# A change to a kernel

A Trainium2 kernel in Tile for eight cores. Each change is traced through the code before it is run; then its result is given, and at the end why.

## The inputs

From the reference program:

~~~python
kernel_name = 'mk_adaln_d1_jaxref_r4_4d9074'
~~~

The reference program's inputs, by name, type and shape, before any split over the cores:

~~~text
L0_attn_x: bfloat16 [4, 1024, 256]
L0_attn_Wq: bfloat16 [256, 256]
L0_attn_Wv: bfloat16 [256, 256]
L0_attn_Wo: bfloat16 [256, 256]
L0_attn_Wg: bfloat16 [256, 256]
L0_attn_beta: bfloat16 [16]
L0_attn_ln_gamma: bfloat16 [256]
L0_attn_ln_beta: bfloat16 [256]
L0_ffn_Wg: bfloat16 [256, 8]
L0_ffn_bg: bfloat16 [8]
L0_ffn_W1: bfloat16 [8, 256, 1024]
L0_ffn_b1: bfloat16 [8, 1024]
L0_ffn_W2: bfloat16 [8, 1024, 256]
L0_ffn_b2: bfloat16 [8, 256]
L0_c: bfloat16 [4, 256]
L0_wmod: bfloat16 [256, 1536]
~~~

## The kernel

This version passes the check below. Parts that the changes do not touch are left out, as marked.

~~~python
import numpy as np
import concourse.bass as bass
from concourse import mybir
from concourse.kernels.custom_comms.operand import get_peer_info
from concourse.libnrt import PhysicalAddress, logical_to_physical_core_id
BF = mybir.dt.bfloat16
F32 = mybir.dt.float32
I32 = mybir.dt.int32
U32 = mybir.dt.uint32
I16 = mybir.dt.int16
ALU = mybir.AluOpType
ACT = mybir.ActivationFunctionType
AX = mybir.AxisListType
D = 256
NT = 4
E = 8
FF = 1024
N0 = 160
NR = N0 - 128
BS = 64
NOV = 3
NBX = 12
W = E * N0
BIG = 512.0
CAP = 1229.0
GROUPS = [list(range(8))]
PIECES = ((0,), (1,), (2,), (3,))
def _rank_pa(arm, r):
    phys = logical_to_physical_core_id(arm.logical - arm.logical % 8 + r, arm.node_id_4)
    return PhysicalAddress.from_phys(phys, node_id=arm.node_id_4)
def input_shard_spec():
    return {
        "L0_attn_x": (("core_a", "core_b"), None, None),
        "L0_c": (("core_a", "core_b"), None),
    }
def _consts():
# ... lines 37 to 46 left out
    for c in range(8):
# ... lines 48 to 50 left out
        for r in range(8):
            core[c, r, 32:160] = 1.0 if r < c else 0.0
    small = np.zeros((128, 32), np.float32)
    small[:, 0:8] = np.arange(8)
# ... lines 55 to 59 left out
def kernel(tc, ins, outs):
    nc = tc.nc
    V, S, G, T = nc.vector, nc.scalar, nc.gpsimd, nc.tensor
# ... lines 63 to 67 left out
    half = nc.sync.snap(pid % 2)
    from contextlib import ExitStack
    with ExitStack() as st:
        cp = st.enter_context(tc.tile_pool(name="const", bufs=1))
        wp = st.enter_context(tc.tile_pool(name="work", bufs=3))
        sta = ExitStack()
        ap = sta.enter_context(tc.tile_pool(name="att", bufs=1))
        ps = sta.enter_context(tc.tile_pool(name="ps", bufs=5, space=bass.MemoryType.PSUM))
        pwarm = sta.enter_context(tc.tile_pool(name="pwarm", bufs=1, space=bass.MemoryType.PSUM))
        psm = sta.enter_context(tc.tile_pool(name="psm", bufs=1, space=bass.MemoryType.PSUM))
        cnt_i = [0]
        cur = [cp]
        def sb(shape, dt=F32, name=None, pool=None):
            pool = pool or cur[0]
            cnt_i[0] += 1
            return pool.tile(shape, dt, name=(name or "t") + str(cnt_i[0]))
        def pst(shape, dt=F32):
            cnt_i[0] += 1
            return ps.tile(shape, dt, tag="g", name="g" + str(cnt_i[0]))
# ... lines 87 to 93 left out
        wz_ps = pwarm.tile([128, 512], F32, name="wz_ps")
        def fill(n):
            for _ in range(n):
                T.matmul(wz_ps[:], lhsT=wz[:, 0:128], rhs=wz[:], start=True, stop=True)
        x_prev = sb([128, NT, D], BF, "xp")
        nc.scalar.dma_start(out=x_prev[:], in_=x_in[0, 0:512, :].rearrange("(i p) d -> p i d", p=128))
# ... lines 100 to 146 left out
        w1 = sb([128, E, 2, FF], BF, "w1")
        w2 = sb([128, E, 8, D], BF, "w2")
        def wload(e):
            nc.sync.dma_start(out=w1[:, e], in_=ins["L0_ffn_W1"][e].rearrange("(k p) f -> p k f", p=128))
            nc.sync.dma_start(out=w2[:, e], in_=ins["L0_ffn_W2"][e].rearrange("(k p) f -> p k f", p=128))
        for e in range(4):
            wload(e)
# ... lines 154 to 156 left out
        G.memset(onecol[:], 1.0 / 256)
        def rstd_of(var_ap, n, floor=False):
            ve = sb([128, n], F32, "ve")
            if floor:
                V.tensor_scalar(out=ve[:], in0=var_ap, scalar1=0.0, scalar2=1e-5, op0=ALU.max, op1=ALU.add)
            else:
                V.tensor_scalar(out=ve[:], in0=var_ap, scalar1=1e-5, scalar2=None, op0=ALU.add)
            r = sb([128, n], F32, "rs")
            G.tensor_tensor(out=r[:], in0=ve[:], in1=mhalf[:, 0:n], op=ALU.pow)
            return r
        def rstd_ms(e2, m, n):
            msq = sb([128, n], F32, "msq")
            V.tensor_tensor(out=msq[:], in0=m, in1=m, op=ALU.mult)
            var = sb([128, n], F32, "var")
            V.tensor_tensor(out=var[:], in0=e2, in1=msq[:], op=ALU.subtract)
            return rstd_of(var[:], n, True)
        def tanh(out, in_, scale):
            S.activation(out=out, in_=in_, func=ACT.Tanh, scale=scale)
        cur[0] = ap
        ET = mybir.EngineType
        man = st.enter_context(ExitStack())
        man.enter_context(tc.manual_schedule(engines={ET.DVE, ET.Activation, ET.Pool, ET.PE}))
        def affine(out, in_, a_, b_, eng=V):
            eng.tensor_scalar(out=out, in0=in_, scalar1=a_, scalar2=b_, op0=ALU.mult, op1=ALU.add)
# ... lines 181 to 192 left out
        def psums(i):
            S.activation(out=junk[:], in_=x_prev[:, i, :], func=ACT.Copy, scale=1.0 / 256, accum_out=xps[:, 0, i : i + 1])
            S.activation(out=junk[:], in_=x_prev[:, i, :], func=ACT.Square, scale=1.0 / 16, accum_out=xps[:, 1, i : i + 1])
        fill(9)
        psums(0)
        stt = sb([128, NT, 6], F32, "st")
        mv = sb([128, NT, 2], F32, "mv")
        r1 = {}
# ... lines 201 to 209 left out
        wt_ps = psm.tile([128, NT, 16], BF, name="wt_ps", tag="sm2")
# ... lines 211 to 217 left out
        mc_ps = psm.tile([128, 32], F32, name="mc_ps", tag="sm")
        for j in range(2):
            T.matmul(mc_ps[:, 12 + j : 13 + j], lhsT=sel16[:, j * 128 : (j + 1) * 128], rhs=lam16[:], start=True, stop=True)
        fill(2)
        def modmm(mc_ps, blks):
            for blk in blks:
                for k in range(2):
                    T.matmul(mc_ps[:, blk : blk + 1], lhsT=wmod[:, k, blk * 128 : (blk + 1) * 128], rhs=sc[:, k : k + 1], start=(k == 0), stop=(k == 1))
# ... lines 226 to 234 left out
        def wtrans(nm):
            wT[nm] = sb([128, 2, D], BF, nm + "T")
            wtp[nm] = pst([128, 2, D], BF)
            for k in range(2):
                for m in range(2):
                    T.transpose(wtp[nm][:, k, m * 128 : (m + 1) * 128], wnat[nm][:, m, k * 128 : (k + 1) * 128], ident)
        def wevac(nm, eng=S):
            if eng is S:
                S.copy(out=wT[nm][:], in_=wtp[nm][:])
            else:
                V.tensor_copy(out=wT[nm][:], in_=wtp[nm][:])
        fill(1)
# ... lines 247 to 258 left out
        def norm(xs_, i, out, r, nm, eng):
            if eng is V:
                V.tensor_scalar(out=out[:, i, :], in0=xs_[:, i, :], scalar1=r, scalar2=nm, op0=ALU.mult, op1=ALU.add)
            else:
                S.activation(out=out[:, i, :], in_=xs_[:, i, :], func=ACT.Identity, scale=r, bias=nm)
        def nmr1(h_):
            t = slice(2 * h_, 2 * h_ + 2)
            V.scalar_tensor_tensor(out=nmr[:, t], in0=mv[:, t, 0], scalar=-1.0, in1=r1[h_][:], op0=ALU.mult, op1=ALU.mult)
        def norm1(i, eng):
            norm(x_own, i, xn, r1[i // 2][:, i % 2 : i % 2 + 1], nmr[:, i : i + 1], eng)
# ... lines 269 to 273 left out
        norm1(0, V)
        rp = rstd_of(varp[:], NT, True)
        norm1(1, V)
        nmr1(1)
# ... lines 278 to 289 left out
        hp_ps = psm.tile([128, 32], F32, name="hp_ps", tag="sm2")
        for k in range(2):
            for i in range(NT):
                T.matmul(hp_ps[:, k * 16 : (k + 1) * 16], lhsT=x_prev[:, i, k * 128 : (k + 1) * 128], rhs=wt[:, 1, i, :], start=(k + i == 0), stop=False, skip_group_check=True)
        for k in range(2):
            for i in range(NT):
                T.matmul(hp_ps[:, k * 16 : (k + 1) * 16], lhsT=mones[:], rhs=wt[:, 2, i, :], start=False, stop=(i == NT - 1), skip_group_check=True)
        hp = sb([128, 2, 16], BF, "hp")
        for k in range(2):
            V.scalar_tensor_tensor(out=hp[:, k, :], in0=hp_ps[:, k * 16 : (k + 1) * 16], scalar=ca1[:, k : k + 1], in1=saw[:, k, :], op0=ALU.mult, op1=ALU.add)
        def proj(nm, j):
            o = pst([128, 512])
            for k in range(2):
                T.matmul(o[:], lhsT=wT[nm][:, k, j * 128 : (j + 1) * 128], rhs=hT[:, k, :], start=(k == 0), stop=(k == 1))
            return o
# ... lines 305 to 307 left out
        cv_ps = psm.tile([128, 2, 16], F32, name="cv_ps", tag="sm")
        for j in range(2):
            for k in range(2):
                T.matmul(cv_ps[:, j, :], lhsT=wT["Wv"][:, k, j * 128 : (j + 1) * 128], rhs=hp[:, k, :], start=(k == 0), stop=(k == 1))
        v_ps.append(proj("Wv", 1))
        carry = sb([128, 2], F32, "carry")
        cvm = sb([128, 2, 16], F32, "cvm")
# ... lines 315 to 335 left out
        def scan(j):
            V.tensor_tensor_scan(out=state[:, j, :], data0=lamc[:, j : j + 1].to_broadcast([128, 512]), data1=v_ps[j][:], initial=carry[:, j : j + 1], op0=ALU.mult, op1=ALU.add)
        scan(0)
        scan(1)
        mc2_ps = psm.tile([128, 12], F32, name="mc2_ps", tag="sm")
# ... lines 341 to 346 left out
        S.copy(out=qs[:, 0, :], in_=q_ps[0][:])
        q_ps.append(proj("Wq", 1))
        modmm(mc2_ps, range(6, 10))
        g_ps.append(proj("Wg", 1))
        S.copy(out=qs[:, 1, :], in_=q_ps[1][:])
        tanh(th[:, 1, :], g_ps[1][:], 0.5)
# ... lines 353 to 365 left out
        for k in range(2):
            for j in range(2):
                T.matmul(yc_ps[j][:], lhsT=(cd if k == j else co), rhs=y[:, k, :], start=(k == 0), stop=(k == 1))
        for j in range(2):
            S.activation(out=yc2[:, j, :], in_=yc_ps[j][:], func=ACT.Square)
# ... lines 371 to 376 left out
        def cmm(t_):
            h_, i = divmod(t_, 2)
            if i == 0:
                cps.append(pst([128, 2, D]))
            T.matmul(cps[h_][:, i, :], lhsT=ident, rhs=x_own[:, t_, :], start=(i == 0), stop=False, skip_group_check=True)
            for k in range(2):
                T.matmul(cps[h_][:, i, :], lhsT=gate[:, k, t_ * 128 : (t_ + 1) * 128], rhs=wogb[:, 1, k, :], start=False, stop=(k == 1), skip_group_check=True)
        cmm(0)
        var_ps = psm.tile([128, NT], F32, name="var_ps", tag="sm2")
        for i in range(NT):
            for k in range(2):
                T.matmul(var_ps[:, i : i + 1], lhsT=yc2[:, k, i * 128 : (i + 1) * 128], rhs=onecol[:], start=(k == 0), stop=(k == 1))
        r2 = rstd_of(var_ps[:], NT)
        for t_ in range(1, NT):
            cmm(t_)
        V.tensor_copy(out=csb[:, 0:2, :], in_=cps[0][:])
        S.copy(out=csb[:, 2:4, :], in_=cps[1][:])
        V.tensor_copy(out=mcol[:, 6:10], in_=mc2_ps[:, 6:10])
        V.tensor_scalar(out=mcol[:, 8:10], in0=mcol[:, 8:10], scalar1=1.0, scalar2=None, op0=ALU.add)
        x1 = sb([128, NT, D], F32, "x1", cp)
        xs = sb([128, 2, NT], F32, "xs")
        for h_ in range(2):
            aps.append(pst([128, 2, D]))
            for i in range(2):
                t_ = 2 * h_ + i
                for k in range(2):
                    T.matmul(aps[h_][:, i, :], lhsT=z[:, k, t_ * 128 : (t_ + 1) * 128], rhs=wogb[:, 0, k, :], start=(k == 0), stop=(k == 1))
        mr_ps = pst([128, D])
        for k in range(2):
            T.matmul(mr_ps[:], lhsT=scb[:, k, :], rhs=wmod[:, k, 1280:1536], start=(k == 0), stop=(k == 1))
        fill(8)
        def x1_of(i):
            V.scalar_tensor_tensor(out=x1[:, i, :], in0=aps[i // 2][:, i % 2, :], scalar=r2[:, i : i + 1], in1=csb[:, i, :], op0=ALU.mult, op1=ALU.add, accum_out=xs[:, 0, i : i + 1])
            S.activation(out=junk[:], in_=x1[:, i, :], func=ACT.Square, scale=1.0 / 16, accum_out=xs[:, 1, i : i + 1])
        cur[0] = cp
        b1c = sb([128, E, 8], F32, "b1c")
        b1p = psm.tile([128, 64], BF, name="b1p", tag="sm2")
        T.transpose(b1p[:], b1n[:], ident[0:64, 0:64])
        xn2 = sb([128, NT, D], BF, "xn2")
        h2T = sb([128, 2, 512], BF, "h2T")
        mm2, r3, nm2 = {}, {}, {}
        def ln2_stats(h_):
            t = slice(2 * h_, 2 * h_ + 2)
            mm2[h_] = sb([128, 2], F32, "mm2")
            V.tensor_scalar(out=mm2[h_][:], in0=xs[:, 0, t], scalar1=-1.0 / 256, scalar2=None, op0=ALU.mult)
            r3[h_] = rstd_ms(xs[:, 1, t], mm2[h_][:], 2)
        def ln2_norm(h_, engs):
            nm2[h_] = sb([128, 2], F32, "nm2")
            V.tensor_tensor(out=nm2[h_][:], in0=mm2[h_][:], in1=r3[h_][:], op=ALU.mult)
            for i, eng in enumerate(engs):
                norm(x1, 2 * h_ + i, xn2, r3[h_][:, i : i + 1], nm2[h_][:, i : i + 1], eng)
            tps = [pst([128, 256], BF), pst([128, 256], BF)]
            for i in range(2):
                for k in range(2):
                    T.transpose(tps[k][:, i * 128 : (i + 1) * 128], xn2[:, 2 * h_ + i, k * 128 : (k + 1) * 128], ident)
            return tps
        def ln2_evac(h_, k, tps):
            c = slice(256 * h_, 256 * h_ + 256)
            if k == 0:
                S.activation(out=h2T[:, 0, c], in_=tps[0][:], func=ACT.Identity, scale=cb1[:, 0:1], bias=sbt[:, 0:1])
            else:
                V.tensor_scalar(out=h2T[:, 1, c], in0=tps[1][:], scalar1=cb1[:, 1:2], scalar2=sbt[:, 1:2], op0=ALU.mult, op1=ALU.add)
        lg_ps = {}
        mx = sb([128, NT, 8], F32, "mx")
        mi = sb([128, NT, 8], U32, "mi")
        def lmm(h_):
            lg_ps[h_] = psm.tile([128, 2, E], F32, name="lg_ps", tag=("sm", "sm2")[h_])
            for n in range(2):
                i = 2 * h_ + n
                T.matmul(lg_ps[h_][:, n, :], lhsT=ones, rhs=bg[:], start=(n == 0), stop=False, skip_group_check=True)
                for k in range(2):
                    T.matmul(lg_ps[h_][:, n, :], lhsT=h2T[:, k, i * 128 : (i + 1) * 128], rhs=wr[:, k, :], start=False, stop=(k == 1), skip_group_check=True)
        def top(h_):
            for n in range(2):
                V.max(out=mx[:, 2 * h_ + n, :], in_=lg_ps[h_][:, n, :])
            for n in range(2):
                V.max_index(out=mi[:, 2 * h_ + n, :], in_max=mx[:, 2 * h_ + n, :], in_values=lg_ps[h_][:, n, :])
        for i in range(NT):
            x1_of(i)
        ln2_stats(0)
        ln2_stats(1)
        S.copy(out=b1c[:].rearrange("p e f -> p (e f)"), in_=b1p[:])
        gbx = sb([128, 3, D], F32, "gbx")
        S.copy(out=gbx[:, 0, :], in_=mr_ps[:])
        ta = ln2_norm(0, (V, S))
        ln2_evac(0, 0, ta)
        fill(1)
        tb = ln2_norm(1, (V, V))
        ln2_evac(0, 1, ta)
        lmm(0)
        for k in range(2):
            ln2_evac(1, k, tb)
        fill(1)
        top(0)
        lmm(1)
        fill(3)
        top(1)
        G.tensor_scalar(out=gbx[:, 1, :], in0=gbx[:, 0, :], scalar1=0.0, scalar2=2.0, op0=ALU.is_ge, op1=ALU.mult)
        G.tensor_scalar(out=gbx[:, 1, :], in0=gbx[:, 1, :], scalar1=-1.0, scalar2=None, op0=ALU.add)
        G.tensor_tensor(out=gbx[:, 2, :], in0=gbx[:, 1, :], in1=gbx[:, 0, :], op=ALU.mult)
        G.tensor_scalar(out=gbx[:, 2, :], in0=gbx[:, 2, :], scalar1=0.25, scalar2=None, op0=ALU.max)
        G.tensor_tensor(out=gbx[:, 0, :], in0=gbx[:, 2, :], in1=gbx[:, 1, :], op=ALU.mult)
        gbrow = gbx[:, 0, :]
        oh = sb([128, NT, 2, E], BF, "oh")
        io8 = small[:, 0:8].unsqueeze(1).unsqueeze(1).to_broadcast([128, NT, 2, E])
        V.tensor_tensor(out=oh[:], in0=mi[:, :, 0:2].unsqueeze(3).to_broadcast([128, NT, 2, E]), in1=io8, op=ALU.is_equal)
        sel = sb([128, NT, E], BF, "sel")
        V.tensor_tensor(out=sel[:], in0=oh[:, :, 0, :], in1=oh[:, :, 1, :], op=ALU.add)
        re_ps = psm.tile([128, NT + 1, E], F32, name="re_ps", tag="sm2")
        for i in range(NT):
            for j in range(i + 1):
                T.matmul(re_ps[:, i, :], lhsT=(ranku if j == i else ones), rhs=sel[:, j, :], start=(j == 0), stop=(j == i))
        for j in range(NT):
            T.matmul(re_ps[:, NT, :], lhsT=ones, rhs=sel[:, j, :], start=(j == 0), stop=(j == NT - 1))
        rank = sb([128, NT + 1, E], F32, "rank")
        V.tensor_copy(out=rank[:], in_=re_ps[:])
        n8 = rank[:, NT, :]
        tot_ps = psm.tile([128, 16], F32, name="tot_ps", tag="sm")
        for i in range(NT):
            T.matmul(tot_ps[:], lhsT=ones, rhs=oh[:, i].rearrange("p k e -> p (k e)"), start=(i == 0), stop=(i == NT - 1))
        fill(1)
        tot = sb([128, 16], F32, "tot")
        S.copy(out=tot[:], in_=tot_ps[:])
        S.copy(out=w1[0:1, 4:8, 0, 0:1], in_=tot[0:1, 0:4].rearrange("p (e o) -> p e o", o=1))
        man.close()
        for e in range(4, E):
            wload(e)
        sta.close()
        pacc = st.enter_context(tc.tile_pool(name="pacc", bufs=1, space=bass.MemoryType.PSUM))
        pg = st.enter_context(tc.tile_pool(name="pg", bufs=1, space=bass.MemoryType.PSUM))
        ph = st.enter_context(tc.tile_pool(name="ph", bufs=2, space=bass.MemoryType.PSUM))
        py = st.enter_context(tc.tile_pool(name="py", bufs=2, space=bass.MemoryType.PSUM))
        pq = st.enter_context(tc.tile_pool(name="pq", bufs=1, space=bass.MemoryType.PSUM))
        xgp = st.enter_context(tc.tile_pool(name="xgp", bufs=5))
        htp = st.enter_context(tc.tile_pool(name="htp", bufs=5))
        allc = sb([8, 16], F32, "allc")
        with tc.collective(replica_groups=GROUPS, shared_outs=[allc[:]], sems=1) as cc:
            (recv,) = cc.sems
            inc_ = cc.remote_dma_broadcast_einops(allc[:], tot[0:1, :], remote_sem=recv, repeat="R p f -> S (R p) f")
            cc.wait_inc(recv, inc_, acquire=[allc[:]])
        Ps = {}
        Pr = sb([128, NT, E * NR], BF, "Pr")
        Po = sb([128, NT, (NOV + 1) * BS], BF, "Po")
        hts = {}
        hto = sb([128, 8, (NOV + 1) * BS], BF, "hto")
        def build(e):
            Ps[e] = xgp.tile([128, NT, N0], BF, name="P")
            for i in range(NT):
                eng = G if i == 3 and e > 1 else V
                eng.tensor_scalar(out=Ps[e][:, i, :], in0=iota[:, 0:N0], scalar1=rank[:, i, e : e + 1], scalar2=None, op0=ALU.is_equal)
            G.tensor_copy(out=Pr[:, :, e * NR : (e + 1) * NR], in_=Ps[e][:, :, 128:N0])
        def gather(key, pv, n):
            gp = pg.tile([128, 2, N0], F32, name="gp")
            gk = [gp[:, 0, 0:n], gp[:, 1, 0:n]]
            if key == 0:
                gk[1] = ph.tile([128, 3, N0], F32, name="h_ps")[:, 0, 0:n]
            xg = xgp.tile([128, 2, N0], BF, name="xg")
            for i in range(NT):
                for k in range(2):
                    T.matmul(gk[k], lhsT=xn2[:, i, k * 128 : (k + 1) * 128], rhs=pv(i), start=(i == 0 and (k == 0 or key == 0)), stop=(i == NT - 1), skip_group_check=True)
                    yield
            for k in range(2):
                if key == 0 and k == 1:
                    S.activation(out=xg[:, k, 0:n], in_=gk[k], func=ACT.Identity, scale=cb1[:, k : k + 1], bias=sbt[:, k : k + 1])
                else:
                    V.tensor_scalar(out=xg[:, k, 0:n], in0=gk[k], scalar1=cb1[:, k : k + 1], scalar2=sbt[:, k : k + 1], op0=ALU.mult, op1=ALU.add)
            xgs[key] = xg
        def up(xg, n, w, bias, out):
            for f in range(8):
                if f % 3 == 0:
                    h_ps = ph.tile([128, 3, N0], F32, name="h_ps")
                for k in range(2):
                    T.matmul(h_ps[:, f % 3, 0:n], lhsT=w(k, f), rhs=xg[:, k, 0:n], start=(f % 3 + k == 0), stop=(k == 1), skip_group_check=True)
                S.activation(out=out(f), in_=h_ps[:, f % 3, 0:n], func=ACT.Gelu_apprx_tanh, bias=bias(f))
                yield
        def run(*gens):
            gens = list(gens)
            while gens:
                for g in list(gens):
                    if next(g, 0) == 0:
                        gens.remove(g)
        xgs = {}
        build(0)
        run(gather(0, lambda i: Ps[0][:, i, :], N0))
        build(1)
        nreg = [None]
        ex, inc = sb([128, E], F32, "ex"), sb([128, E], F32, "inc")
        eji = sb([128, NBX + 1], I32, "eji")
        oe = sb([128, NBX, E], F32, "oe")
        w1o = sb([128, NOV, 2, FF], BF, "w1o")
        w2o = sb([128, NOV, 8, D], BF, "w2o")
        rx = sb([128, NT, E], F32, "rx")
        oc = sb([128, NT, NOV + 1], F32, "oc")
        b1o = sb([128, NOV + 1, 8], F32, "b1o")
        def oregs():
            cmpn = sb([128, E, 8], F32, "cmpn")
            V.tensor_tensor(out=cmpn[:], in0=n8.unsqueeze(2).to_broadcast([128, E, 8]), in1=small[:, 8:16].unsqueeze(1).to_broadcast([128, E, 8]), op=ALU.is_gt)
            nb = sb([128, E], F32, "nb")
            V.tensor_reduce(out=nb[:], in_=cmpn[:], op=ALU.add, axis=AX.X)
            V.tensor_tensor_scan(out=inc[:], data0=onesf[:, 0:8], data1=nb[:], initial=0.0, op0=ALU.mult, op1=ALU.add)
            V.tensor_tensor(out=ex[:], in0=inc[:], in1=nb[:], op=ALU.subtract)
            jio = small[:, 16 : 16 + NBX].unsqueeze(2).to_broadcast([128, NBX, E])
            le = sb([128, NBX, E], F32, "le")
            V.tensor_tensor(out=le[:], in0=inc[:].unsqueeze(1).to_broadcast([128, NBX, E]), in1=jio, op=ALU.is_le)
            ej = sb([128, NBX], F32, "ej")
            V.tensor_reduce(out=ej[:], in_=le[:], op=ALU.add, axis=AX.X)
            V.tensor_scalar(out=eji[:, 0:NBX], in0=ej[:], scalar1=7.0, scalar2=None, op0=ALU.min)
            V.tensor_copy(out=eji[:, NBX : NBX + 1], in_=inc[:, 7:8])
            V.tensor_tensor(out=oe[:], in0=ex[:].unsqueeze(1).to_broadcast([128, NBX, E]), in1=jio, op=ALU.is_le)
            V.tensor_tensor(out=oe[:], in0=oe[:], in1=le[:], op=ALU.subtract)
            for j in range(NOV):
                er = nc.sync.value_load(eji[0:1, j : j + 1], min_val=0, max_val=7)
                nc.sync.dma_start(out=w1o[:, j], in_=ins["L0_ffn_W1"][bass.ds(er, 1), :, :].rearrange("o (k p) f -> p (o k) f", p=128))
                nc.sync.dma_start(out=w2o[:, j], in_=ins["L0_ffn_W2"][bass.ds(er, 1), :, :].rearrange("o (k p) f -> p (o k) f", p=128))
            ex64 = sb([128, E], F32, "ex64")
            V.tensor_scalar(out=ex64[:], in0=ex[:], scalar1=64.0, scalar2=None, op0=ALU.mult)
            V.tensor_tensor(out=rx[:], in0=rank[:, 0:NT, :], in1=ex64[:].unsqueeze(1).to_broadcast([128, NT, E]), op=ALU.add)
            nreg[0] = nc.values_load(eji[0:1, NBX : NBX + 1], min_val=0, max_val=NBX)
        def bsl(j):
            j = min(j, NOV)
            return slice(j * BS, (j + 1) * BS)
        def oprep(j, onehot, rows_):
            t1 = wp.tile([128, NT, E], F32, name="t1")
            V.tensor_tensor(out=t1[:], in0=rows_, in1=onehot.unsqueeze(1).to_broadcast([128, NT, E]), op=ALU.mult)
            V.tensor_reduce(out=oc[:, :, j], in_=t1[:], op=ALU.add, axis=AX.X)
            if j < NOV:
                V.tensor_scalar(out=oc[:, :, j], in0=oc[:, :, j], scalar1=-64.0 * j, scalar2=None, op0=ALU.add)
            t2 = wp.tile([128, 8, E], F32, name="t2")
            V.tensor_tensor(out=t2[:], in0=b1c[:].rearrange("p e f -> p f e"), in1=onehot.unsqueeze(1).to_broadcast([128, 8, E]), op=ALU.mult)
            V.tensor_reduce(out=b1o[:, j, :], in_=t2[:], op=ALU.add, axis=AX.X)
            for i in range(NT):
                V.tensor_scalar(out=Po[:, i, bsl(j)], in0=iota[:, N0 : N0 + BS], scalar1=oc[:, i, j : j + 1], scalar2=None, op0=ALU.is_equal)
        acc_ps = pacc.tile([128, NT, D], F32, name="acc_ps", tag="acc")
        Gt = sb([128, NT, E], BF, "Gt")
        b2g = sb([8, D], BF, "b2g")
        G.tensor_tensor(out=b2g[:], in0=b2[:], in1=gbrow[0:8, :], op=ALU.mult)
        def capacity():
            dlt = sb([128, NT], F32, "dlt")
            V.tensor_tensor(out=dlt[:], in0=mx[:, :, 1], in1=mx[:, :, 0], op=ALU.subtract)
            tg = sb([128, NT], F32, "tg")
            tanh(tg[:], dlt[:], 0.5)
            gk = sb([128, NT, 2], F32, "gk")
            V.tensor_scalar(out=gk[:, :, 0], in0=tg[:], scalar1=-0.5, scalar2=0.5, op0=ALU.mult, op1=ALU.add)
            V.tensor_scalar(out=gk[:, :, 1], in0=tg[:], scalar1=0.5, scalar2=0.5, op0=ALU.mult, op1=ALU.add)
            cu_ps = pq.tile([128, NT + 2, 16], F32, name="cu_ps", tag="ct")
            def ohr(i):
                return oh[:, i, :, :].rearrange("p k e -> p (k e)")
            for i in range(NT):
                for j in range(i + 1):
                    T.matmul(cu_ps[:, i, :], lhsT=(ut if j == i else ones), rhs=ohr(j), start=(j == 0), stop=(j == i))
            T.matmul(cu_ps[:, NT, :], lhsT=core[0:8, 32:160], rhs=allc[:], start=True, stop=True)
            T.matmul(cu_ps[:, NT + 1, 0:8], lhsT=onesf[0:8, 0:128], rhs=allc[:, 0:8], start=True, stop=True)
            off = sb([128, 16], F32, "off")
            V.tensor_copy(out=off[:], in_=cu_ps[:, NT, :])
            V.tensor_tensor(out=off[:, 8:16], in0=off[:, 8:16], in1=cu_ps[:, NT + 1, 0:8], op=ALU.add)
            cu = sb([128, NT, 16], F32, "cu")
            V.tensor_tensor(out=cu[:], in0=cu_ps[:, 0:NT, :], in1=off[:].unsqueeze(1).to_broadcast([128, NT, 16]), op=ALU.add)
            pm = sb([128, NT * 2, E], F32, "pm")
            V.tensor_tensor(out=pm[:].rearrange("p (i k) e -> p i (k e)", k=2), in0=cu[:], in1=oh[:].rearrange("p i k e -> p i (k e)"), op=ALU.mult)
            pos = sb([128, NT * 2], F32, "pos")
            V.tensor_reduce(out=pos[:], in_=pm[:], op=ALU.add, axis=AX.X)
            gkk = sb([128, NT * 2], F32, "gkk")
            V.scalar_tensor_tensor(out=gkk[:], in0=pos[:], scalar=CAP, in1=gk[:].rearrange("p i k -> p (i k)"), op0=ALU.is_lt, op1=ALU.mult)
            ohg = sb([128, NT, 2, E], F32, "ohg")
            V.tensor_tensor(out=ohg[:].rearrange("p i k e -> p (i k) e"), in0=oh[:].rearrange("p i k e -> p (i k) e"), in1=gkk[:].unsqueeze(2).to_broadcast([128, NT * 2, E]), op=ALU.mult)
            V.tensor_tensor(out=Gt[:], in0=ohg[:, :, 0, :], in1=ohg[:, :, 1, :], op=ALU.add)
            gT_ps = pq.tile([8, 512], BF, name="gT_ps", tag="ct")
            for i in range(NT):
                T.transpose(gT_ps[:, i * 128 : (i + 1) * 128], Gt[:, i, :], ident)
            gT = sb([8, 512], BF, "gT")
            V.tensor_copy(out=gT[:], in_=gT_ps[:])
            for i in range(NT):
                T.matmul(acc_ps[:, i, :], lhsT=gT[:, i * 128 : (i + 1) * 128], rhs=b2g[:], start=(i % 2 == 0), stop=False, skip_group_check=True)
        def ctile(pv, n, out):
            ct_ps = pq.tile([128, 512], BF, name="ct_ps", tag="ct")
            for i in range(NT):
                T.transpose(ct_ps[0:n, i * 128 : (i + 1) * 128], pv(i), ident)
                if i % 2:
                    yield
            ct = wp.tile([128, 512], BF, name="ct")
            V.tensor_copy(out=ct[0:n, :], in_=ct_ps[0:n, :])
            out.append(ct)
        def combine(ct, n, y):
            for i in range(NT):
                T.matmul(acc_ps[:, i, :], lhsT=ct[0:n, i * 128 : (i + 1) * 128], rhs=y[0:n, :], start=False, stop=False, skip_group_check=True)
                yield
        def main_down(e):
            o = []
            yield from ctile(lambda i: Ps[e][:, i, 0:128], 128, o)
            yp = py.tile([128, 264], F32, name="yp")
            for i in range(NT):
                T.matmul(yp[:, 256:257], lhsT=Ps[e][:, i, 0:128], rhs=Gt[:, i, e : e + 1], start=(i == 0), stop=(i == NT - 1), skip_group_check=True)
            gs = wp.tile([128, 1], F32, name="gs")
            V.tensor_copy(out=gs[:], in_=yp[:, 256:257])
            yield
            for f in range(8):
                T.matmul(yp[:, 0:256], lhsT=hts[e][:, f, 0:128], rhs=w2[:, e, f, :], start=False, stop=(f == 7), skip_group_check=True)
                yield
            y = wp.tile([128, D], BF, name="ye")
            V.scalar_tensor_tensor(out=y[:], in0=yp[:, 0:256], scalar=gs[:], in1=gbrow, op0=ALU.mult, op1=ALU.mult)
            yield
            yield from combine(o[0], 128, y)
        def cols_down(pv, parts, n, gate):
            o = []
            yield from ctile(pv, n, o)
            yt_ps = py.tile([128, 264], F32, name="yp")
            c = 0
            for h_, w_, w in parts:
                for m in range(2):
                    for f in range(8):
                        T.matmul(yt_ps[:, m * 128 + c : m * 128 + c + w_], lhsT=w(f, m), rhs=h_(f), start=(c + m + f == 0), stop=(f == 7), skip_group_check=True)
                        if f % 4 == 3:
                            yield
                c += w_
            gs = gate(yt_ps)
            yield
            yt = wp.tile([128, 2, 128], BF, name="yt")
            V.tensor_copy(out=yt[:, :, 0:c], in_=yt_ps[:, 0:256].rearrange("p (m c) -> p m c", m=2)[:, :, 0:c])
            yield
            yield
            yr_ps = pq.tile([128, D], BF, name="yr_ps", tag="ct")
            for m in range(2):
                T.transpose(yr_ps[0:c, m * 128 : (m + 1) * 128], yt[:, m, 0:c], ident)
            y = wp.tile([128, D], BF, name="ye")
            V.scalar_tensor_tensor(out=y[0:c, :], in0=yr_ps[0:c, :], scalar=gs[0:c, :], in1=gbrow[0:c, :], op0=ALU.mult, op1=ALU.mult)
            yield
            yield
            yield from combine(o[0], n, y)
        def obl_down(grp, w2f):
            n = BS * len(grp)
            c0 = min(grp[0], NOV) * BS
            parts = [(lambda f, j=j: hto[:, f, bsl(j)], BS, lambda f, m, j=j: w2f(j, f, m)) for j in grp]
            def gate(ps_):
                gv = ps_[0:n, 256:264]
                for i in range(NT):
                    T.matmul(gv, lhsT=Po[:, i, c0 : c0 + n], rhs=Gt[:, i, :], start=False, stop=(i == NT - 1), skip_group_check=True)
                gs = wp.tile([128, 1], F32, name="gs")
                gm = wp.tile([128, E], F32, name="gm")
                for q, j in enumerate(grp):
                    r = slice(q * BS, (q + 1) * BS)
                    V.scalar_tensor_tensor(out=gm[r, :], in0=ps_[r, 256:264], scalar=1.0, in1=oe[r, j, :], op0=ALU.mult, op1=ALU.mult, accum_out=gs[r, :])
                return gs
            return cols_down(lambda i: Po[:, i, c0 : c0 + n], parts, n, gate)
        def rem_down(g):
            es = range(4 * g, 4 * g + 4)
            parts = [(lambda f, x=x: hts[x][:, f, 128:N0], NR, lambda f, m, x=x: w2[:, x, f, m * 128 : (m + 1) * 128]) for x in es]
            def gate(ps_):
                for i in range(NT):
                    T.matmul(ps_[:, 256:260], lhsT=Pr[:, i, g * 128 : (g + 1) * 128], rhs=Gt[:, i, 4 * g : 4 * g + 4], start=False, stop=(i == NT - 1), skip_group_check=True)
                gs = wp.tile([128, 1], F32, name="gs")
                gm = wp.tile([128, E], F32, name="gm")
                V.scalar_tensor_tensor(out=gm[:, 0:4], in0=ps_[:, 256:260], scalar=1.0, in1=small[:, 28:32], op0=ALU.mult, op1=ALU.mult, accum_out=gs[:])
                return gs
            return cols_down(lambda i: Pr[:, i, g * 128 : (g + 1) * 128], parts, 128, gate)
        def w1s(j, k, f):
            return w1o[:, j, k, f * 128 : (f + 1) * 128]
        def w2s(j, f, m):
            return w2o[:, j, f, m * 128 : (m + 1) * 128]
        def main_up(e):
            hts[e] = htp.tile([128, 8, N0], BF, name="ht")
            return up(xgs.pop(e), N0, lambda k, f: w1[:, e, k, f * 128 : (f + 1) * 128], lambda f: b1c[:, e, f : f + 1], lambda f: hts[e][:, f, :])
        def o_up(j, w1f):
            return up(xgs.pop(8 + j), BS, lambda k, f: w1f(j, k, f), lambda f: b1o[:, j, f : f + 1], lambda f: hto[:, f, bsl(j)])
        def o_gather(j):
            return gather(8 + j, lambda i: Po[:, i, bsl(j)], BS)
        units = [0, 1, 2, 3, 8, 4, 9, 5, 10, 6, 7]
        side = []
        def pull(n):
            while n > 0 and side:
                if next(side[0], 0) == 0:
                    side.pop(0)
                else:
                    n -= 1
        held = 14
        for u_i, u in enumerate(units):
            if u == 7:
                last_rem = rem_down(1)
            if u < 6:
                build(u + 2)
            if u == 2:
                for j in range(NOV):
                    oprep(j, oe[:, j, :], rx[:])
            nxt = units[u_i + 1] if u_i + 1 < len(units) else None
            g = iter(())
            if nxt is not None:
                g = o_gather(nxt - 8) if nxt >= 8 else gather(nxt, lambda i: Ps[nxt][:, i, :], N0)
            uu = main_up(u) if u < 8 else o_up(u - 8, w1s)
            for f in range(8):
                next(uu)
                next(g, 0)
                pull(2)
                if u == 7:
                    for _ in range(min(2, held)):
                        next(last_rem)
                        held -= 1
            run(g)
            if u == 0:
                capacity()
            if u == 1:
                oregs()
            if u < 7:
                side.append(main_down(u))
            if u == 5:
                side.append(rem_down(0))
            if u == 9:
                side.append(obl_down([0, 1], w2s))
            if u == 10:
                side.append(obl_down([2], w2s))
        pull(1000)
        d1 = main_down(7)
        for _ in range(3):
            next(d1)
        for _ in range(held + 5):
            next(last_rem)
        for _ in range(9):
            next(d1)
        next(last_rem)
        next(last_rem)
        run(d1, last_rem)
        with tc.If(nreg[0] > NOV):
            exj, incj, rxj = sb([128, E], F32, "exj"), sb([128, E], F32, "incj"), sb([128, NT, E], F32, "rxj")
            V.tensor_scalar(out=exj[:], in0=ex[:], scalar1=float(NOV), scalar2=None, op0=ALU.subtract)
            V.tensor_scalar(out=incj[:], in0=inc[:], scalar1=float(NOV), scalar2=None, op0=ALU.subtract)
            V.tensor_scalar(out=rxj[:], in0=rx[:], scalar1=64.0 * NOV, scalar2=None, op0=ALU.subtract)
            with tc.For_i(0, nreg[0] - NOV):
                lej = wp.tile([128, E], F32, name="lej")
                V.tensor_scalar(out=lej[:], in0=incj[:], scalar1=0.0, scalar2=None, op0=ALU.is_le)
                ejf = wp.tile([128, 1], F32, name="ejf")
                V.tensor_reduce(out=ejf[:], in_=lej[:], op=ALU.add, axis=AX.X)
                ejx = wp.tile([128, 1], I32, name="ejx")
                V.tensor_scalar(out=ejx[:], in0=ejf[:], scalar1=7.0, scalar2=None, op0=ALU.min)
                V.scalar_tensor_tensor(out=oe[:, NOV, :], in0=exj[:], scalar=0.0, in1=lej[:], op0=ALU.is_le, op1=ALU.subtract)
                oprep(NOV, oe[:, NOV, :], rxj[:])
                for t_, d_ in ((exj, 1.0), (incj, 1.0), (rxj, 64.0)):
                    V.tensor_scalar(out=t_[:], in0=t_[:], scalar1=d_, scalar2=None, op0=ALU.subtract)
                er = T.value_load(ejx[0:1, 0:1], min_val=0, max_val=7)
                run(o_gather(NOV))
                run(o_up(NOV, lambda j, k, f: w1[:, bass.ds(er, 1), k, f * 128 : (f + 1) * 128].rearrange("p o f -> p (o f)")))
                run(obl_down([NOV], lambda j, f, m: w2[:, bass.ds(er, 1), f, m * 128 : (m + 1) * 128].rearrange("p o f -> p (o f)")))
        mine = sb([128, NT * D], BF, "mine")
        for i in range(NT):
            V.tensor_tensor(out=mine[:, i * D : (i + 1) * D], in0=acc_ps[:, i, :], in1=x1[:, i, :], op=ALU.add)
        every = sb([128, len(PIECES), 8, NT * D // len(PIECES)], BF, "every")
        out_v = outs[0].rearrange("b (h i p) d -> p i (b h) d", h=2, i=NT, p=128)
        with tc.collective(replica_groups=GROUPS, shared_outs=[every[:]], sems=len(PIECES)) as cc:
            for arm in tc.SwitchCoreId([mybir.EngineType.Pool, mybir.EngineType.SP, mybir.EngineType.Activation]):
                r = arm.logical % 8
                if r:
                    pa = _rank_pa(arm, 0)
                    mask = get_peer_info(arm.pa, pa).peer_dma_mask
                    for q, ii in enumerate(PIECES):
                        i0, i1 = ii[0], ii[-1] + 1
                        cc.remote_dma(
                            every[:, q, r, :],
                            mine[:, i0 * D : i1 * D],
                            remote_sem=cc.sems[q],
                            pid=pa.pnc,
                            routing_id=pa.rid,
                            dma_engine_mask=mask,
                        )
                else:
                    cc.wait_entry_barrier(synchronizes=[every[:]])
                    got = sum(get_peer_info(_rank_pa(arm, x), arm.pa).peer_dma_mask.bit_count() for x in range(1, 8))
                    for i in range(NT):
                        (nc.sync if i % 2 == 0 else nc.scalar).dma_start(out=out_v[:, i, 0, :], in_=mine[:, i * D : (i + 1) * D])
                    for q, ii in enumerate(PIECES):
                        cc.wait_inc(cc.sems[q], got, acquire=[every[:, q]])
                        for n, i in enumerate(ii):
                            eng = nc.sync if q % 2 == 0 else nc.scalar
                            eng.dma_start(out=out_v[:, i, 1:8, :], in_=every[:, q, 1:8, n * D : (n + 1) * D])
~~~

## The check

Each version is built for the chip and then run in the instruction-level simulator with its race detector on. The run must end, and the outputs must be finite and agree with the reference within bounds. A version can fail by a data race, a semaphore race, a deadlock, NaN or inf, wrong values, a read of memory that it has not written, or a refusal by the build. The simulator fills memory that was never written with NaN and refuses most reads of bytes that still belong to an earlier tile. Tile gives a tile its slot at its first write; tiles of one tag take their slots in the order in which the code first writes them, while other ready work may be reordered; a deadlock over slots is found when the kernel is built. The race detector takes semaphore waits and drains, with what follows from them, as order. Queue order serves between TensorE's matmuls and transposes, except in the row-tile case below; on another engine it does not order a compute instruction's write after an earlier compute instruction's read, whatever the distance. It also counts as data races, when nothing orders them, two engines on one PSUM bank and 32-partition quadrant, reads included; two matmuls from different row tiles of one tiling mode into one bank and quadrant; and two Pool instructions in which different Q7 cores both read or both write the same 16 partitions, the cores being counted from each operand's start partition. A wait on an engine's compute instruction covers its earlier compute instructions. Most reads of SBUF or PSUM bytes last written under another tensor's name are refused, padding included.

## Change 1, to the kernel above

~~~diff
--- before.py
+++ after.py
@@ -508,7 +508,7 @@
         py = st.enter_context(tc.tile_pool(name="py", bufs=2, space=bass.MemoryType.PSUM))
         pq = st.enter_context(tc.tile_pool(name="pq", bufs=1, space=bass.MemoryType.PSUM))
         xgp = st.enter_context(tc.tile_pool(name="xgp", bufs=5))
-        htp = st.enter_context(tc.tile_pool(name="htp", bufs=5))
+        htp = st.enter_context(tc.tile_pool(name="htp", bufs=6))
         allc = sb([8, 16], F32, "allc")
         with tc.collective(replica_groups=GROUPS, shared_outs=[allc[:]], sems=1) as cc:
             (recv,) = cc.sems
@@ -556,6 +556,8 @@
                     if next(g, 0) == 0:
                         gens.remove(g)
         xgs = {}
+        man2 = st.enter_context(ExitStack())
+        man2.enter_context(tc.manual_schedule(engines={ET.Activation, ET.PE}))
         build(0)
         run(gather(0, lambda i: Ps[0][:, i, :], N0))
         build(1)
@@ -626,6 +628,7 @@
                     T.matmul(cu_ps[:, i, :], lhsT=(ut if j == i else ones), rhs=ohr(j), start=(j == 0), stop=(j == i))
             T.matmul(cu_ps[:, NT, :], lhsT=core[0:8, 32:160], rhs=allc[:], start=True, stop=True)
             T.matmul(cu_ps[:, NT + 1, 0:8], lhsT=onesf[0:8, 0:128], rhs=allc[:, 0:8], start=True, stop=True)
+            yield
             off = sb([128, 16], F32, "off")
             V.tensor_copy(out=off[:], in_=cu_ps[:, NT, :])
             V.tensor_tensor(out=off[:, 8:16], in0=off[:, 8:16], in1=cu_ps[:, NT + 1, 0:8], op=ALU.add)
@@ -640,11 +643,13 @@
             ohg = sb([128, NT, 2, E], F32, "ohg")
             V.tensor_tensor(out=ohg[:].rearrange("p i k e -> p (i k) e"), in0=oh[:].rearrange("p i k e -> p (i k) e"), in1=gkk[:].unsqueeze(2).to_broadcast([128, NT * 2, E]), op=ALU.mult)
             V.tensor_tensor(out=Gt[:], in0=ohg[:, :, 0, :], in1=ohg[:, :, 1, :], op=ALU.add)
+            yield
             gT_ps = pq.tile([8, 512], BF, name="gT_ps", tag="ct")
             for i in range(NT):
                 T.transpose(gT_ps[:, i * 128 : (i + 1) * 128], Gt[:, i, :], ident)
             gT = sb([8, 512], BF, "gT")
             V.tensor_copy(out=gT[:], in_=gT_ps[:])
+            yield
             for i in range(NT):
                 T.matmul(acc_ps[:, i, :], lhsT=gT[:, i * 128 : (i + 1) * 128], rhs=b2g[:], start=(i % 2 == 0), stop=False, skip_group_check=True)
         def ctile(pv, n, out):
@@ -664,16 +669,17 @@
             o = []
             yield from ctile(lambda i: Ps[e][:, i, 0:128], 128, o)
             yp = py.tile([128, 264], F32, name="yp")
-            for i in range(NT):
-                T.matmul(yp[:, 256:257], lhsT=Ps[e][:, i, 0:128], rhs=Gt[:, i, e : e + 1], start=(i == 0), stop=(i == NT - 1), skip_group_check=True)
+            for f in range(8):
+                T.matmul(yp[:, 0:256], lhsT=hts[e][:, f, 0:128], rhs=w2[:, e, f, :], start=(f == 0), stop=(f == 7), skip_group_check=True)
+                yield
+            for i in range(NT):
+                T.matmul(yp[:, 256:257], lhsT=Ps[e][:, i, 0:128], rhs=Gt[:, i, e : e + 1], start=False, stop=(i == NT - 1), skip_group_check=True)
             gs = wp.tile([128, 1], F32, name="gs")
             V.tensor_copy(out=gs[:], in_=yp[:, 256:257])
-            yield
-            for f in range(8):
-                T.matmul(yp[:, 0:256], lhsT=hts[e][:, f, 0:128], rhs=w2[:, e, f, :], start=False, stop=(f == 7), skip_group_check=True)
-                yield
             y = wp.tile([128, D], BF, name="ye")
             V.scalar_tensor_tensor(out=y[:], in0=yp[:, 0:256], scalar=gs[:], in1=gbrow, op0=ALU.mult, op1=ALU.mult)
+            yield
+            yield
             yield
             yield from combine(o[0], 128, y)
         def cols_down(pv, parts, n, gate):
@@ -748,6 +754,8 @@
                 else:
                     n -= 1
         held = 14
+        cap = capacity()
+        plan = ((1, 2), (1, 3), (2, 1), (2, 3))
         for u_i, u in enumerate(units):
             if u == 7:
                 last_rem = rem_down(1)
@@ -761,22 +769,27 @@
             if nxt is not None:
                 g = o_gather(nxt - 8) if nxt >= 8 else gather(nxt, lambda i: Ps[nxt][:, i, :], N0)
             uu = main_up(u) if u < 8 else o_up(u - 8, w1s)
+            if u < 2:
+                side.append(main_down(u))
             for f in range(8):
                 next(uu)
                 next(g, 0)
-                pull(2)
+                if u > 1:
+                    pull(2)
+                else:
+                    next(side[u if f > 1 else 0])
+                if (u, f) in plan:
+                    next(cap, 0)
                 if u == 7:
                     for _ in range(min(2, held)):
                         next(last_rem)
                         held -= 1
             run(g)
-            if u == 0:
-                capacity()
             if u == 1:
                 oregs()
-            if u < 7:
+            if 1 < u < 7:
                 side.append(main_down(u))
-            if u == 5:
+            if u == 3:
                 side.append(rem_down(0))
             if u == 9:
                 side.append(obl_down([0, 1], w2s))
@@ -784,15 +797,16 @@
                 side.append(obl_down([2], w2s))
         pull(1000)
         d1 = main_down(7)
-        for _ in range(3):
+        for _ in range(2):
             next(d1)
-        for _ in range(held + 5):
+        for _ in range(held + 6):
             next(last_rem)
         for _ in range(9):
             next(d1)
         next(last_rem)
         next(last_rem)
         run(d1, last_rem)
+        man2.close()
         with tc.If(nreg[0] > NOV):
             exj, incj, rxj = sb([128, E], F32, "exj"), sb([128, E], F32, "incj"), sb([128, NT, E], F32, "rxj")
             V.tensor_scalar(out=exj[:], in0=ex[:], scalar1=float(NOV), scalar2=None, op0=ALU.subtract)
~~~

### Trace

1. The diff, hunk by hunk.
   - `htp` goes from 5 to 6 slots of `[128, 8, N0]` BF, 2560 B per partition each.
   - `man2` opens `tc.manual_schedule` on Activation and PE before `build(0)`, and closes before `tc.If`.
   - `capacity()` gains three `yield`s: after the `cu_ps` matmuls, after `Gt`, and after the `gT` copy. It becomes a generator of four segments.
   - `main_down`: the eight 256-column matmuls into `yp` come first, with `start=(f == 0)`. The gate column 256 follows with `start=False`, and there are two more yields before `combine`.
   - `cap` and `plan = ((1, 2), (1, 3), (2, 1), (2, 3))` are created.
   - The unit loop appends `main_down(0)` and `main_down(1)` before their own f loops, steps them directly for `u` 0 and 1, and steps `cap` at the planned points.
   - `rem_down(0)` moves from `u == 5` to `u == 3`.
   - The tail uses 2 instead of 3 steps of `d1`, and `held + 6` instead of `held + 5` of `last_rem`.

2. Space. `htp` grows by 2560 B. The total cannot be formed from the printed lines (_consts and other parts are left out). PSUM pools are unchanged: `acc_ps` takes 4·256·4 = 4096 B, two banks, then pg 1, ph 2, py 2, pq 1, eight in all. No PSUM growth.

3. The new order inside `yp`. Does `start=False` on column 256 add onto old data? The f = 0 matmul has `start=True`. By the Trainium skill's page on PSUM it clears the written bits of the whole 2 KiB bank in the quadrants written. `yp` is 264·4 = 1056 B in one bank and the output covers 128 partitions, so all four quadrants are cleared. The first gate matmul finds clear bits and overwrites, and the next three add. Columns 0:256 and 256 are disjoint. The reordering is sound.

4. Steps of `main_down(e)`, counted by `next`:
   - 1: `ct_ps` first written, transposes i = 0, 1.
   - 2: transposes i = 2, 3.
   - 3: `V.tensor_copy(out=ct[0:n, :], in_=ct_ps[0:n, :])`, then f = 0.
   - 4 to 10: f = 1 to 7.
   - 11: gate matmuls reading `Gt`, then `gs` and `y`.
   - 12 and 13: empty.
   - 14 to 17: `combine` i = 0 to 3.

5. Trip u = 0. `side = [md0]` and `side[u if f > 1 else 0]` is always md0, so f = 0..7 takes steps 1..8. At loop f = 2, step 3 reads `hts[0][:, 0]`, which `next(uu)` wrote at loop f = 0. Step 8 at loop f = 7 reads row 5. Every read trails its write, so nothing is read early. No `plan` entry has u = 0.

6. Trip u = 1. `side = [md0, md1]`. Loop f = 0 takes md0 step 9, and f = 1 takes md0 step 10. md0 does not reach `Gt` yet. At f = 2 the index is 1: md1 step 1 runs, writes `ct_ps` i = 0, 1 and stops at the yield after i = 1. In the same trip `(1, 2)` is in `plan`, so `next(cap, 0)` runs segment 1, whose PE work is the `cu_ps` matmuls.

7. Which slot does `cu_ps` need? `pq` has `bufs=1`, and `cu_ps`, `gT_ps`, `ct_ps` and `yr_ps` all carry `tag="ct"`. One slot serves all. md0's `ct_ps` was copied out at its step 3, in u = 0, so it can be released. md1's `ct_ps` has its first write before `cu_ps` in code order and takes the slot. Its later accessors are the transposes i = 2, 3 (md1 step 2, at loop f = 3) and the V copy (md1 step 3, at f = 4). Both lie after the `cu_ps` matmuls in the code.

8. Can PE run those two transposes before the `cu_ps` matmuls? `tc.manual_schedule(engines={ET.Activation, ET.PE})` keeps PE in code order here, and `man2.close()` comes only after the tail. So on PE: md1 transposes 0, 1; the `cu_ps` matmuls; md1 transposes 2, 3. The first `cu_ps` matmul needs the slot. The slot frees only after the copy of md1's `ct_ps`, which needs transposes 2, 3, which are queued behind that matmul. This is a cycle. In the old code `capacity()` ran whole after u = 0 with PE unpinned, and `side` was still empty.

9. Might DVE be the way out, since it is not pinned? The copy `V.tensor_copy(out=ct[0:n, :], ...)` can move on DVE, but it reads all 512 columns and cannot precede transposes 2, 3. The slot stays held, so the cycle stands.

10. Remaining places: the order on `acc_ps`. At u = 2, `pull(2)` takes md0 steps 11, 12 at f = 0; 13, 14 at f = 1; 15, 16 at f = 2; and 17 at f = 3. `Gt` is written in segment 2 at `(1, 3)`, earlier in code than step 11, so that read is served. `combine` i = 0 (step 14) lands at f = 1 with `start=False`. Segment 4 of `cap`, with `start=(i % 2 == 0)` into `acc_ps`, runs only at `(2, 3)`, after md0's four `combine` matmuls. Its `start=True` at i = 0 and i = 2 clears the bits of both banks and overwrites, so expert 0's main contribution would be lost. That is a second fault, of values, reachable only if the program could be scheduled.

11. Other uses of the slot. At `(2, 1)` segment 3 writes `gT_ps`. md1 has by then taken steps 1..6 (f = 2..7 of u = 1), past its copy, so that would be free.

12. `htp` and the tail. With 6 slots, `hts[6]` is the seventh tile and waits for `hts[0]`, whose last reader is `rem_down(0)`. That is appended at u = 3, behind md3. `main_down(7)` takes 2 steps before `last_rem` goes on, so its `ct_ps` has all four transposes, but its copy comes only at step 3, after `held + 6` steps of `last_rem`. `held` starts at 14 and falls by 2 in each of the first seven trips of u = 7, to 0, and u = 7 is the last unit. Six more steps of `last_rem` follow. `cols_down` takes 2 yields for `ctile`, then 4 parts · 2 · 2 = 16, so 18 in all before the gate; 14 + 6 = 20 steps reach the gate and the `yt` copy, while `yr_ps` comes on the 22nd. It therefore follows d1's next nine steps, which hold the copy. No conflict there.

13. Weighing. The cycle of step 8 follows from printed lines alone, on one single-slot tag with PE pinned, and holds on every schedule. It is met while slots are assigned at the build. The lost `acc_ps` sums of step 10 would need a run, so they rank second. The forecast is a deadlock over the `ct` slot, found when the kernel is built.

Verdict before the run: it deadlocks (chance of passing: 3 in 100).

### Result

The version deadlocked.

~~~text
concourse.bass_interp.DeadlockException: Deadlock detected!
Tile P_1028 (needed by I-1032, InstTensorScalarPtr from kernel.py::526) is waiting for a slot of tag 'P' (without tag= or offset=, a tile's tag is its name) of pool 'xgp' (bufs=5); all of that tag's slots are held by P_656, P_675, P_694, P_754, P_912.
Tile cu_ps_788 (needed by I-789, InstMatmult from kernel.py::628) is waiting for a slot of tag 'ct' of pool 'pq' (bufs=1); all of that tag's slots are held by ct_ps_778.
If the tiles on a line above must be live at the same time, raise bufs= for their tag or give some of them another tag.
Core 0, ins I-790, InstMatmult from kernel.py::628 deadlocked waiting for instruction I-789, InstMatmult from kernel.py::628 to start in instruction I-790
Core 0, ins I-791, InstMatmult from kernel.py::628 deadlocked waiting for instruction I-790, InstMatmult from kernel.py::628 to start in instruction I-791
Core 0, ins I-794, InstMatmult from kernel.py::628 deadlocked waiting for instruction I-793, InstMatmult from kernels/tile_own_c
~~~

## Trying a fix

Step 8 found this: `cu_ps_788` waits at I-789 while `ct_ps_778` holds tag `ct`; the P_1028 line is likely backlog, and the message is cut. Segment 1 must follow md1's transposes 2, 3. Step 10's slip is mended too: segment 4 must precede `combine` at (2, 1).

~~~diff
--- before.py
+++ after.py
@@ -756,5 +756,5 @@
         held = 14
         cap = capacity()
-        plan = ((1, 2), (1, 3), (2, 1), (2, 3))
+        plan = ((1, 4), (1, 5), (1, 7), (2, 0))
         for u_i, u in enumerate(units):
             if u == 7:
~~~

At (1, 4) md1 has taken its step 3, so its four transposes and the copy precede `cu_ps`, and `gT_ps` at (1, 7) precedes the next `ct_ps`. Segment 4 at (2, 0) follows md0 steps 11 and 12 and precedes its step 14, so no sum is cleared. The P tiles of experts 0 and 1 are last read at u = 2. Left risks: the SBUF total with six `htp` slots, and register loads under `man2`. Neither looks likely to fail. Chance of passing: 86 in 100.

The patched version passed the check.

The patched version passed (in the simulator, not on a chip), with five `xgp` slots: the P line needed no cure of its own. The patch cures both faults; the run did not show the second alone. "Segment 1 must follow" is too strong: before md1's first step, at f = 2 of u = 1, also avoids the cycle. Given up: segment 3 comes two trips after segment 2 instead of six, so less PE work stands in code order between them.

## Why change 1 failed

A slot is released only after all accessors of its tile, and an engine pinned to code order cannot bring a later accessor forward. So a second tile of a one-slot tag may not be written on that engine while the first still has accessors queued there. The unpinned DVE copy may stand later in the code. Before the change, `capacity()` ran whole after u = 0, with `side` empty and PE not pinned.

The build stops while the instructions are being ordered, so no program exists and nothing reaches a chip.

The trace in hindsight. Steps 6 to 9 decided it, and the message confirms the pair they name. The `P` line was not foreseen; it is downstream, since `Ps[0]` is last read at u = 2, behind the blocked matmuls on PE.

Step 10's second fault holds on recount, though no run showed it. The patched version does not have it: the last segment of `capacity()` runs at `(2, 0)`, after steps 11 and 12 of `main_down(0)`, and `combine` starts with step 14 at f = 1. The space sum left open in step 2 did not decide, and the patched version passed with six `htp` slots.

To carry over. When generators that share a single-slot tag are interleaved on an engine pinned to code order, check at each yield whether the slot's holder still has accessors that are, or depend on, later instructions of that engine, since a new tile of the tag written there then waits on instructions queued behind it.
